# Narrower token rows that carry the layer-norm scale and shift, with each expert slot normalised on the Vector engine after loading

A Trainium2 kernel in raw Bass, reviewed for correctness before it was run.

## The reference

~~~python
import numpy as np
import jax
import jax.numpy as jnp
def _softmax(x, axis=-1):
    return jax.nn.softmax(x, axis=axis)
def _gelu(x):
    return jax.nn.gelu(x, approximate=True)
def _silu(x):
    return jax.nn.silu(x)
def _sigmoid(x):
    return jax.nn.sigmoid(x)
def _layernorm(x, axis=-1, eps=1e-05):
    m = jnp.mean(x, axis=axis, keepdims=True)
    v = jnp.var(x, axis=axis, keepdims=True)
    return (x - m) / jnp.sqrt(v + eps)
def _scatter_add(tgt, idx, src, axis=0):
    return tgt.at[idx].add(src)
def _segment_sum(src, seg, n):
    return jax.ops.segment_sum(src, seg, n)
kernel_name = 'mk_macaron_d1_jaxref_r8_4f13b4'
def setup_inputs(seed: int=0):
    np.random.seed(seed)
    _w = jnp.asarray
    def _L0_attn_setup():
        import jax, jax.numpy as jnp
        import numpy as np
        E = 128
        H = 16
        D = E // H
        B = 2
        N = 1024
        CHUNK = 128
        LAYER_IDX = 0
        NUM_LAYERS = 12
        EPS = 1e-05
        def _build_slopes(n):
            def po2(m):
                start = 2.0 ** (-2.0 ** (-(np.log2(m) - 3)))
                return [start * start ** i for i in range(m)]
            if np.log2(n).is_integer():
                return po2(n)
            closest = 2 ** int(np.floor(np.log2(n)))
            return po2(closest) + _build_slopes(2 * closest)[0::2][:n - closest]
        def _slope_rate():
            s = np.array(_build_slopes(H), dtype=np.float32)
            s = s * (1.0 - LAYER_IDX / (NUM_LAYERS - 1) + 1e-05)
            return jnp.asarray(s)
        def lightning_attn(q, k, v, s):
            b, h, n, d = q.shape
            nc = n // CHUNK
            idx = jnp.arange(CHUNK, dtype=q.dtype)
            diff = idx[:, None] - idx[None, :]
            mask = jnp.where(diff >= 0, jnp.exp(-s[:, None, None] * diff), 0.0)
            lam_q = jnp.exp(-s[:, None] * (idx + 1.0))
            lam_k = jnp.exp(-s[:, None] * (CHUNK - 1.0 - idx))
            lam_c = jnp.exp(-s * CHUNK)
            def to_chunks(t):
                return t.reshape(b, h, nc, CHUNK, d).transpose(2, 0, 1, 3, 4)
            qc, kc, vc = (to_chunks(q), to_chunks(k), to_chunks(v))
            def step(kv, xs):
                qi, ki, vi = xs
                scores = jnp.einsum('bhid,bhjd->bhij', qi, ki) * mask
                o = jnp.einsum('bhij,bhjd->bhid', scores, vi)
                o = o + lam_q[:, :, None] * jnp.einsum('bhid,bhde->bhie', qi, kv)
                kv = lam_c[:, None, None] * kv + jnp.einsum('bhid,bhie->bhde', ki * lam_k[:, :, None], vi)
                return (kv, o)
            kv0 = jnp.zeros((b, h, d, d), q.dtype)
            _, o = jax.lax.scan(step, kv0, (qc, kc, vc))
            return o.transpose(1, 2, 0, 3, 4).reshape(b, h, n, d)
        key = jax.random.key(seed)
        ks = jax.random.split(key, 8)
        sc = 1.0 / np.sqrt(E)
        return {'x': jax.random.normal(ks[0], (B, N, E), jnp.float32), 'Wq': jax.random.normal(ks[1], (E, E), jnp.float32) * sc, 'Wk': jax.random.normal(ks[2], (E, E), jnp.float32) * sc, 'Wv': jax.random.normal(ks[3], (E, E), jnp.float32) * sc, 'Wo': jax.random.normal(ks[4], (E, E), jnp.float32) * sc, 'gamma': jnp.ones((E,), jnp.float32), 'beta': jnp.zeros((E,), jnp.float32), 'Wg1': jax.random.normal(ks[5], (E, D), jnp.float32) * sc, 'Wg2': jax.random.normal(ks[6], (D, E), jnp.float32) * (1.0 / np.sqrt(D))}
    _L0_attn_in = _L0_attn_setup()
    def _L0_ffn_setup():
        import jax, jax.numpy as jnp
        import numpy as np
        D_MODEL, D_FF, N_EXP = (128, 512, 8)
        key = jax.random.key(seed)
        ks = jax.random.split(key, 8)
        s = lambda fan_in: 1.0 / np.sqrt(fan_in)
        x = jax.random.normal(ks[0], (4, 256, D_MODEL), dtype=jnp.float32)
        Wr = jax.random.uniform(ks[1], (N_EXP, D_MODEL), jnp.float32, -s(D_MODEL), s(D_MODEL))
        br = jax.random.uniform(ks[2], (N_EXP,), jnp.float32, -s(D_MODEL), s(D_MODEL))
        W1 = jax.random.uniform(ks[3], (N_EXP, D_FF, D_MODEL), jnp.float32, -s(D_MODEL), s(D_MODEL))
        b1 = jax.random.uniform(ks[4], (N_EXP, D_FF), jnp.float32, -s(D_MODEL), s(D_MODEL))
        W2 = jax.random.uniform(ks[5], (N_EXP, D_MODEL, D_FF), jnp.float32, -s(D_FF), s(D_FF))
        b2 = jax.random.uniform(ks[6], (N_EXP, D_MODEL), jnp.float32, -s(D_FF), s(D_FF))
        return {'x': x, 'Wr': Wr, 'br': br, 'W1': W1, 'b1': b1, 'W2': W2, 'b2': b2}
    _L0_ffn_in = _L0_ffn_setup()
    _d = {'L0_attn_x': _L0_attn_in['x'], 'L0_attn_Wq': _L0_attn_in['Wq'], 'L0_attn_Wk': _L0_attn_in['Wk'], 'L0_attn_Wv': _L0_attn_in['Wv'], 'L0_attn_Wo': _L0_attn_in['Wo'], 'L0_attn_gamma': _L0_attn_in['gamma'], 'L0_attn_beta': _L0_attn_in['beta'], 'L0_attn_Wg1': _L0_attn_in['Wg1'], 'L0_attn_Wg2': _L0_attn_in['Wg2'], 'L0_ffn_Wr': _L0_ffn_in['Wr'], 'L0_ffn_br': _L0_ffn_in['br'], 'L0_ffn_W1': _L0_ffn_in['W1'], 'L0_ffn_b1': _L0_ffn_in['b1'], 'L0_ffn_W2': _L0_ffn_in['W2'], 'L0_ffn_b2': _L0_ffn_in['b2']}
    _x0 = _d['L0_attn_x']
    _d['L0_attn_x'] = jax.random.normal(jax.random.fold_in(jax.random.key(seed), 1), (4, 1024, 128), dtype=_x0.dtype)
    del _x0
    return _d
def reference(L0_attn_x, L0_attn_Wq, L0_attn_Wk, L0_attn_Wv, L0_attn_Wo, L0_attn_gamma, L0_attn_beta, L0_attn_Wg1, L0_attn_Wg2, L0_ffn_Wr, L0_ffn_br, L0_ffn_W1, L0_ffn_b1, L0_ffn_W2, L0_ffn_b2):
    def _L0_attn_ref(x, Wq, Wk, Wv, Wo, gamma, beta, Wg1, Wg2):
        import jax, jax.numpy as jnp
        import numpy as np
        E = 128
        H = 16
        D = E // H
        B = 2
        N = 1024
        CHUNK = 128
        LAYER_IDX = 0
        NUM_LAYERS = 12
        EPS = 1e-05
        def _build_slopes(n):
            def po2(m):
                start = 2.0 ** (-2.0 ** (-(np.log2(m) - 3)))
                return [start * start ** i for i in range(m)]
            if np.log2(n).is_integer():
                return po2(n)
            closest = 2 ** int(np.floor(np.log2(n)))
            return po2(closest) + _build_slopes(2 * closest)[0::2][:n - closest]
        def _slope_rate():
            s = np.array(_build_slopes(H), dtype=np.float32)
            s = s * (1.0 - LAYER_IDX / (NUM_LAYERS - 1) + 1e-05)
            return jnp.asarray(s)
        def lightning_attn(q, k, v, s):
            b, h, n, d = q.shape
            nc = n // CHUNK
            idx = jnp.arange(CHUNK, dtype=q.dtype)
            diff = idx[:, None] - idx[None, :]
            mask = jnp.where(diff >= 0, jnp.exp(-s[:, None, None] * diff), 0.0)
            lam_q = jnp.exp(-s[:, None] * (idx + 1.0))
            lam_k = jnp.exp(-s[:, None] * (CHUNK - 1.0 - idx))
            lam_c = jnp.exp(-s * CHUNK)
            def to_chunks(t):
                return t.reshape(b, h, nc, CHUNK, d).transpose(2, 0, 1, 3, 4)
            qc, kc, vc = (to_chunks(q), to_chunks(k), to_chunks(v))
            def step(kv, xs):
                qi, ki, vi = xs
                scores = jnp.einsum('bhid,bhjd->bhij', qi, ki) * mask
                o = jnp.einsum('bhij,bhjd->bhid', scores, vi)
                o = o + lam_q[:, :, None] * jnp.einsum('bhid,bhde->bhie', qi, kv)
                kv = lam_c[:, None, None] * kv + jnp.einsum('bhid,bhie->bhde', ki * lam_k[:, :, None], vi)
                return (kv, o)
            kv0 = jnp.zeros((b, h, d, d), q.dtype)
            _, o = jax.lax.scan(step, kv0, (qc, kc, vc))
            return o.transpose(1, 2, 0, 3, 4).reshape(b, h, n, d)
        b, n, e = x.shape
        s = _slope_rate()
        silu = jax.nn.silu
        q = silu(x @ Wq)
        k = silu(x @ Wk)
        v = silu(x @ Wv)
        split = lambda t: t.reshape(b, n, H, D).transpose(0, 2, 1, 3)
        o = lightning_attn(split(q), split(k), split(v), s)
        o = o.transpose(0, 2, 1, 3).reshape(b, n, e)
        mu = jnp.mean(o, axis=-1, keepdims=True)
        var = jnp.var(o, axis=-1, keepdims=True)
        o = (o - mu) * jax.lax.rsqrt(var + EPS) * gamma + beta
        gate = jax.nn.sigmoid(x @ Wg1 @ Wg2)
        return o * gate @ Wo
    def _L0_ffn_ref(x, Wr, br, W1, b1, W2, b2):
        import jax, jax.numpy as jnp
        import numpy as np
        D_MODEL, D_FF, N_EXP = (128, 512, 8)
        B, S, D = x.shape
        xf = x.reshape(-1, D)
        logits = xf @ Wr.T + br
        expert_idx = jnp.argmax(logits, axis=-1)
        h = jax.nn.relu(jnp.einsum('td,efd->etf', xf, W1) + b1[:, None, :])
        y = jnp.einsum('etf,edf->etd', h, W2) + b2[:, None, :]
        out = y[expert_idx, jnp.arange(xf.shape[0])]
        return out.reshape(B, S, D)
    x = L0_attn_x
    x = x + 0.5 * _L0_ffn_ref(_layernorm(x, axis=-1), L0_ffn_Wr, L0_ffn_br, L0_ffn_W1, L0_ffn_b1, L0_ffn_W2, L0_ffn_b2)
    x = x + _L0_attn_ref(_layernorm(x, axis=-1), L0_attn_Wq, L0_attn_Wk, L0_attn_Wv, L0_attn_Wo, L0_attn_gamma, L0_attn_beta, L0_attn_Wg1, L0_attn_Wg2)
    x = x + 0.5 * _L0_ffn_ref(_layernorm(x, axis=-1), L0_ffn_Wr, L0_ffn_br, L0_ffn_W1, L0_ffn_b1, L0_ffn_W2, L0_ffn_b2)
    return x
_drawn_inputs = setup_inputs
def setup_inputs(seed=0):
    import zlib
    import numpy as np
    out = dict(_drawn_inputs(seed))
    spreads = {'L0_attn_gamma': (1.0, 0.2), 'L0_attn_beta': (0.0, 0.1)}
    factors = {'L0_ffn_b1': 2.772}
    for name, (base, spread) in spreads.items():
        noise = np.random.default_rng([zlib.crc32(name.encode()), seed]).standard_normal(out[name].shape)
        drawn = base * np.exp(spread * noise) if base else spread * noise
        out[name] = jnp.asarray(drawn.astype(out[name].dtype))
    for name, factor in factors.items():
        out[name] = (out[name] * factor).astype(out[name].dtype)
    return out
~~~

## The kernel before

This version passed the check below.

Parts that the change does not touch are left out, as marked.

~~~python
from collections import namedtuple
from contextlib import ExitStack
import numpy as np
import concourse.bass as bass
from concourse import mybir
F32 = mybir.dt.float32
BF16 = mybir.dt.bfloat16
I32 = mybir.dt.int32
ALU = mybir.AluOpType
ACT = mybir.ActivationFunctionType
AX_X = mybir.AxisListType.X
P = 128
BATCH, SEQ, D = 4, 1024, 128
STEPS = SEQ // P
TOKEN_TILES = BATCH * STEPS
EXPERTS, FF = 8, 512
FB = FF // P
GROUPS = 2
GROUP_STEPS = STEPS // GROUPS
GROUP_TILES = TOKEN_TILES // GROUPS
SLOT_TILES = GROUP_TILES + EXPERTS - 1
LAYER_TILES = GROUPS * SLOT_TILES
LAYERS = 2
UNITS = LAYERS * GROUPS
NO_TOKEN = BATCH * SEQ
HEADS = 16
HD = D // HEADS
PAIRS = HEADS // 2
UH = HD * HD
UW = HEADS * UH
EPS = 1e-5
ROW = 272
ID_AT = 2 * D
RING = 24
W1_BUFS = 4
LOAD_SEMS = 8
SCATTER_SEMS = 12
ROUND = 1.5 * 2.0 ** 23
RSQRT_MAGIC = float(0x5F3759DF + 0x00800000)
ROOT_3_8 = float(np.sqrt(3 / 8))
CONST = {}
_at = 0
for _name, _width in (("ident", P), ("carry_mask", P), ("decay_q", P), ("decay_k", P), ("decay_c", 1),
                      ("upper", P), ("ones", P), ("not_first", EXPERTS * GROUP_TILES),
                      ("prefer", EXPERTS), ("slot_tile", SLOT_TILES), ("token", TOKEN_TILES)):
    CONST[_name] = (_at, _width)
    _at += _width
CONST_W = _at
Step = namedtuple("Step", "n par")
BIAS_W = FF + D
# ... lines 51 to 61 left out
        self.eng.wait_ge(self.sem, self.k)
def build(nc, x, w1t, bias, w2t, wrt, br, wqkv, wg1t, wg2, wo, gamma, beta, decay, const, out):
    with ExitStack() as ctx:
        def sb(name, shape, dt=F32):
            return ctx.enter_context(nc.sbuf_tensor(name, shape, dt))
        def pb(name, shape=(P, 512)):
            return ctx.enter_context(nc.psum_tensor(name, list(shape), F32))
        def sem(name):
            return ctx.enter_context(nc.semaphore(name))
        slots_in = [nc.dram_tensor(f"slots_in{u}", (SLOT_TILES * P, ROW), F32, kind="Internal").ap() for u in range(UNITS)]
        x1 = nc.dram_tensor("x1", (BATCH * SEQ, D), F32, kind="Internal").ap()
        rows = sb("rows", [P, TOKEN_TILES * ROW])
        ring = sb("ring", [P, RING * ROW])
        w1_ring = [sb(f"w1_ring{i}", [P, FF]) for i in range(W1_BUFS)]
        w2_sb = sb("w2_sb", [P, EXPERTS * FF])
        b1_rows = sb("b1_rows", [EXPERTS, FF])
        b1_t = sb("b1_t", [P, EXPERTS * FB])
        b2_sb = sb("b2_sb", [P, EXPERTS * D])
        b1_cur = [sb(f"b1_cur{i}", [P, FB]) for i in range(2)]
        slot_xT = [sb(f"slot_xT{i}", [P, P]) for i in range(2)]
        hT_a, hT_b = ([sb(f"hT_{h}{i}", [P, 2 * P]) for i in range(2)] for h in "ab")
        fill = sb("fill", [P, ROW])
        decay_sb = sb("decay_sb", [P, HEADS * P])
        const_sb = sb("const_sb", [P, CONST_W])
        wr_sb = sb("wr_sb", [P, EXPERTS])
        br_sb = sb("br_sb", [P, EXPERTS])
# ... lines 88 to 121 left out
        ended = logits[0:1, 0:SLOT_TILES * EXPERTS]
        slot_of_f = sb("slot_of_f", [P, GROUP_TILES])
        owner_f = sb("owner_f", [1, SLOT_TILES])
        owner_ff = sb("owner_ff", [1, LAYER_TILES], I32)
        owner_d = sb("owner_d", [1, LAYER_TILES], I32)
        owner_fb = sb("owner_fb", [1, LAYER_TILES], I32)
        slot_of = [sb(f"slot_of{u}", [P, GROUP_TILES], I32) for u in range(UNITS)]
        AHEAD, OUTPUT, ROUTED = 0, BATCH, 2 * BATCH
        LN_W = max(3 * BATCH, GROUP_TILES)
        st = sb("st", [P, LN_W, 6])
        mean2, var, yy, tt, uu = (sb(n, [P, LN_W]) for n in ("mean2", "var", "yy", "tt", "uu"))
        rstd = [sb(f"rstd{i}", [P, LN_W]) for i in range(2)]
        shift = [sb(f"shift{i}", [P, LN_W]) for i in range(2)]
        bank = [pb(f"bank{i}") for i in range(8)]
        def cst(name, rows_=P):
            a, w = CONST[name]
            return const_sb[0:rows_, a:a + w]
        ident = cst("ident")
        onehot = cst("upper")
        per_batch = lambda ap, w=D: ap.rearrange("p (b d) -> p b d", b=BATCH)
        rows_v = rows[:, :].rearrange("p (t w) -> p t w", w=ROW)
        row_of = lambda t: rows[:, t * ROW:(t + 1) * ROW]
        x_of = lambda t: rows[:, t * ROW:t * ROW + D]
        n_of = lambda t: rows[:, t * ROW + D:t * ROW + 2 * D]
        x_of_step = lambda s: rows_v[:, s * BATCH:(s + 1) * BATCH, 0:D]
        in_ring = lambda G, lo=0, hi=ROW: ring[:, G % RING * ROW + lo:G % RING * ROW + hi]
        ids_in_ring = lambda G: in_ring(G, ID_AT, ID_AT + 1).bitcast(I32)
        x_loaded = [sem(f"x_loaded{c}") for c in range(STEPS)]
        const_loaded, decay_loaded = sem("const_loaded"), sem("decay_loaded")
        router_loaded, attn_w_loaded = sem("router_loaded"), sem("attn_w_loaded")
        w2_loaded, b1_loaded, b2_loaded = sem("w2_loaded"), sem("b1_loaded"), sem("b2_loaded")
        fill_ready, ids_ready = sem("fill_ready"), sem("ids_ready")
        slots_filled = [sem(f"slots_filled{u}") for u in range(UNITS)]
        bf_ready, wg_ready, wg_copied = sem("bf_ready"), sem("wg_ready"), sem("wg_copied")
        by_unit = lambda name: [sem(f"{name}{u}") for u in range(UNITS)]
        rnT_ready, rnT_copied, rows_kept = sem("rnT_ready"), sem("rnT_copied"), sem("rows_kept")
        logits_ready, logits_added = sem("logits_ready"), sem("logits_added")
        logits_added0 = [sem(f"logits_added0_{g}") for g in range(GROUPS)]
        ln_chain0 = [sem(f"ln_chain0_{g}") for g in range(GROUPS)]
        route_chain, onehot_ready, counts_ready, counts_read, slots_known, owners_known = (
            by_unit("route_chain"), by_unit("onehot_ready"), by_unit("counts_ready"), by_unit("counts_read"),
            by_unit("slots_known"), by_unit("owners_known"))
        rows_sorted = by_unit("rows_sorted")
        slot_loaded = [sem(f"slot_loaded{r}") for r in range(LOAD_SEMS)]
        scattered = [sem(f"scattered{r}") for r in range(SCATTER_SEMS)]
        w1_loaded = [sem(f"w1_loaded{r}") for r in range(W1_BUFS)]
        xT_ready, xT_copied, b1_copied = sem("xT_ready"), sem("xT_copied"), sem("b1_copied")
        up_a, up_b, relu_a, relu_b = sem("up_a"), sem("up_b"), sem("relu_a"), sem("relu_b")
        down_done, biased, y_done = sem("down_done"), sem("biased"), sem("y_done")
        ln_chain, ln_ready, xn_done, xnT_ready, xnT_copied = (
            sem("ln_chain"), sem("ln_ready"), sem("xn_done"), sem("xnT_ready"), sem("xnT_copied"))
        qkv_ready, qkv_done, gate_ready, gate_done = sem("qkv_ready"), sem("qkv_done"), sem("gate_ready"), sem("gate_done")
        outer_done, kd_done, qT_ready, qdT_done = sem("outer_done"), sem("kd_done"), sem("qT_ready"), sem("qdT_done")
        state_ready, qS_done, o_in_done = sem("state_ready"), sem("qS_done"), sem("o_in_done")
        inter_ready, o_done, delta_ready, delta_copied, carry_done = (
            sem("inter_ready"), sem("o_done"), sem("delta_ready"), sem("delta_copied"), sem("carry_done"))
        on_done, onT_ready, onT_copied, gated, wo_ready, res_done = (
            sem("on_done"), sem("onT_ready"), sem("onT_copied"), sem("gated"),
            sem("wo_ready"), sem("res_done"))
# ... lines 181 to 184 left out
        TURNS = range(-1, STEPS)
        ln_turn = lambda k: max(k + 1, 0)
        EARLY_SCATTERS = 6
        ROUTE_TURN = GROUP_STEPS - 1 + 3
        xT_bank, bank_a, bank_b, y_bank = bank[0], bank[1], bank[2], bank[6]
        counts_bank = bank[5]
        router_bank = [bank[4], bank[7]]
        SMALL = 11
# ... lines 193 to 207 left out
        def _(sp):
# ... lines 209 to 212 left out
            def fill_slots(u):
                sp.dma_start(slots_in[u].rearrange("(p t) w -> p t w", p=P),
                             fill[:, :].unsqueeze(1).to_broadcast([P, SLOT_TILES, ROW])).then_inc(slots_filled[u], 16)
            sp.wait_ge(fill_ready, 3)
            fill_slots(0)
            fill_slots(1)
            def load_slot(G):
                u = unit_of(G)
                if first_of_unit(G):
                    sp.wait_ge(rows_sorted[u], 16 * GROUP_TILES)
                if G >= RING:
                    wait_scattered(sp, G - RING)
                at = (G - u * SLOT_TILES) * P
                sp.dma_start(in_ring(G), slots_in[u][at:at + P, :]).then_inc(slot_loaded[G % LOAD_SEMS], 16)
            def load_w1(G):
                if first_of_unit(G):
# ... lines 229 to 235 left out
            SLOTS_AHEAD, W1_AHEAD, X1_AT = 6, 3, 32
            def loads(first, end, hooks):
                for G in range(first - SLOTS_AHEAD, end):
                    if G in hooks:
                        hooks[G]()
                    if G + SLOTS_AHEAD < end:
                        load_slot(G + SLOTS_AHEAD)
                    if first <= G + W1_AHEAD < end:
                        load_w1(G + W1_AHEAD)
            def first_group_back():
# ... lines 246 to 252 left out
            for c in range(GROUP_STEPS, STEPS):
                load_x1(c)
            fill_slots(2)
            fill_slots(3)
            loads(LAYER_TILES, LAYERS * LAYER_TILES, {})
            for G in range(LAYERS * LAYER_TILES - SCATTER_SEMS, LAYERS * LAYER_TILES):
                wait_scattered(sp, G)
        @block.gpsimd
        def _(pool):
            pool.memset(fill[:, 0:ID_AT], 0.0).then_inc(fill_ready, 1)
            pool.memset(fill[:, ID_AT + 1:ROW], 0.0).then_inc(fill_ready, 1)
            pool.memset(fill[:, ID_AT:ID_AT + 1].bitcast(I32), NO_TOKEN).then_inc(fill_ready, 1)
            pool.memset(rows_v[:, :, ID_AT + 1:ROW], 0.0).then_inc(ids_ready, 1)
            pool.memset(carry[:, :], 0.0).then_inc(carry_done, 1)
            def sort_rows(u):
                pool.wait_ge(rows_kept, (u + 1) * GROUP_STEPS)
                pool.wait_ge(ids_ready, 2)
                pool.wait_ge(slots_known[u], 1)
                pool.wait_ge(slots_filled[u], 16)
                for t in range(GROUP_TILES):
                    pool.indirect_dma_start(
                        slots_in[u], bass.IndirectOffsetOnAxis(ap=slot_of[u][:, t:t + 1], axis=0),
                        row_of(u % GROUPS * GROUP_TILES + t), None).then_inc(rows_sorted[u], 16)
            def scatter(first, end):
                for G in range(first, end):
                    pool.wait_ge(y_done, G + 1)
                    if G >= SCATTER_SEMS:
                        wait_scattered(pool, G - SCATTER_SEMS)
                    pool.indirect_dma_start(
                        x1 if layer_of(G) == 0 else out, bass.IndirectOffsetOnAxis(ap=ids_in_ring(G), axis=0),
                        in_ring(G, 0, D), None, bounds_check=NO_TOKEN - 1,
                        oob_is_err=False).then_inc(scattered[G % SCATTER_SEMS], 16)
            def decay_keys(n):
                pool.wait_ge(qkv_done, BATCH * (n + 1))
                wait(pool, delta_ready, n - 1)
                pool.tensor_tensor(per_batch(kd[n % 2][:, :]),
                                   qkv[n % 2][:, :].rearrange("p (b w) -> p b w", b=BATCH)[:, :, D:2 * D],
                                   cst("decay_k").unsqueeze(1).to_broadcast([P, BATCH, D]), ALU.mult).then_inc(kd_done, 1)
            def update_carry(n):
                pool.wait_ge(delta_copied, n + 1)
                pool.tensor_tensor(per_batch(carry_new[:, :]), per_batch(carry_new[:, :]),
                                   cst("carry_mask").unsqueeze(1).to_broadcast([P, BATCH, D]),
                                   ALU.mult).then_inc(delta_masked, 1)
                pool.wait_ge(delta_masked, n + 1)
                pool.wait_ge(carry_aged, n + 1)
                pool.tensor_tensor(carry[:, :], carry[:, :], carry_new[:, :], ALU.add).then_inc(carry_done, 1)
            def outer_products(n):
                pool.wait_ge(qkv_done, BATCH * (n + 1))
                wait(pool, state_ready, PAIRS * (n - 1))
                for h in range(2):
                    if n > 0 or h > 0:
# ... lines 304 to 320 left out
        def _(act):
# ... lines 322 to 337 left out
            def normalise(dst, src, par, col, done):
                for b in range(BATCH):
                    nc.scalar.activation(dst[:, b * D:(b + 1) * D], src(b), ACT.Identity,
                                         bias=shift[par][:, col + b:col + b + 1],
                                         scale=rstd[par][:, col + b:col + b + 1]).then_inc(done, 1)
            def route_copy(r, par, src):
                act.wait_ge(rnT_ready, r + 1)
                wait(act, logits_ready, r - 1)
                nc.scalar.activation(rnT[par][:, :], src[:, :], ACT.Copy).then_inc(rnT_copied, 1)
            def expert_pass(l, between):
                base, end = l * LAYER_TILES, (l + 1) * LAYER_TILES
                def copy_xT(G):
                    act.wait_ge(xT_ready, G + 1)
                    wait(act, up_b, G - 1)
                    nc.scalar.activation(slot_xT[G % 2][:, :], xT_bank[:, 0:P], ACT.Copy).then_inc(xT_copied, 1)
                def copy_b1(G):
                    if first_of_unit(G):
# ... lines 355 to 357 left out
                    wait(act, relu_a, G - 1)
                    nc.scalar.activation(b1_cur[G % 2][:, :], b1_t[:, bass.ds(e, FB)], ACT.Copy).then_inc(b1_copied, 1)
                def relu_first(G):
                    act.wait_ge(up_a, G + 1)
                    act.wait_ge(b1_copied, G + 1)
                    wait(act, down_done, G - 1)
                    for f in range(2):
# ... lines 365 to 375 left out
            def attn_front(s):
                act.wait_ge(xnT_ready, s.n + 1)
                wait(act, gate_ready, s.n - 1)
                nc.scalar.activation(xnT[s.par][:, :], bank[5][:, :], ACT.Copy).then_inc(xnT_copied, 1)
                if s.n >= 2:
                    age_carry(s.n - 2)
# ... lines 382 to 398 left out
                normalise(o_n, lambda b: o_all[:, b * D:(b + 1) * D], k % 2, OUTPUT, on_done)
            def output_copy(k):
                act.wait_ge(onT_ready, k)
                wait(act, gated, k - 1)
                nc.scalar.activation(o_nT[:, :], bank[3][:, :], ACT.Identity, bias=gb_sb[:, 1:2],
                                     scale=gb_sb[:, 0:1]).then_inc(onT_copied, 1)
            def normalise_routed(k):
                act.wait_ge(ln_ready, ln_turn(k) + 1)
                for b in range(BATCH):
                    t, col = (k - 2) * BATCH + b, ROUTED + b
                    last = nc.scalar.activation(n_of(t), x_of(t), ACT.Identity,
                                                bias=shift[k % 2][:, col:col + 1], scale=rstd[k % 2][:, col:col + 1])
                last.then_inc(rows_kept, 1)
            def age_carry(k):
                act.wait_ge(delta_ready, k + 1)
                act.wait_ge(carry_done, k + 1)
                act.wait_ge(inter_ready, k + 1)
                nc.scalar.activation(carry[:, :], carry[:, :], ACT.Copy, scale=cst("decay_c")).then_inc(carry_aged, 1)
                nc.scalar.activation(carry_new[:, :], bank[6][:, :], ACT.Copy).then_inc(delta_copied, 1)
            def normalise_ahead(n, par, col):
                wait(act, xnT_ready, n)
                normalise(xn, lambda b: x_of(n * BATCH + b), par, col, xn_done)
            def first_ahead(n):
                act.wait_ge(ln_ready, 1)
                normalise_ahead(n, 0, n * BATCH)
# ... lines 424 to 441 left out
            def normalise_step(r):
                for b in range(BATCH):
                    t, col = r * BATCH + b, (r - GROUP_STEPS) * BATCH + b
                    last = nc.scalar.activation(n_of(t), x_of(t), ACT.Identity, bias=shift[1][:, col:col + 1],
                                                scale=rstd[1][:, col:col + 1])
                last.then_inc(rows_kept, 1)
            act.wait_ge(table_loaded, 1)
            for r in range(GROUP_STEPS):
                route_copy(r, r % 2, bank[r % 2])
            act.wait_ge(ln_chain0[1], SMALL + 2)
            act.wait_ge(rows_kept, GROUP_STEPS)
            normalise_step(GROUP_STEPS)
            for r in range(GROUP_STEPS, STEPS):
# ... lines 455 to 459 left out
            nc.scalar.activation(b1_t[:, :].rearrange("p (e f) -> p f e", f=FB),
                                 bank[7][:, D:D + EXPERTS * FB].rearrange("p (f e) -> p f e", f=FB),
                                 ACT.Copy).then_inc(wg_copied, 1)
            act.wait_ge(wg_copied, 1)
            expert_pass(0, {41: lambda: first_ahead(0), 44: lambda: first_ahead(1)})
# ... lines 465 to 473 left out
        def _(dve):
            def tile_stats(col, src, tiles=BATCH):
                for b in range(tiles):
                    last = nc.vector.bn_stats(st[:, col + b, :], src(b))
                return last
            def small(i, lo, hi, par, chain, base, ready):
                c = slice(lo, hi)
                stt = nc.vector.scalar_tensor_tensor
                dve.wait_ge(chain, base + i + 1)
                if i == 0:
                    nc.vector.tensor_tensor(mean2[:, c], st[:, c, 1], st[:, c, 4], ALU.add)
# ... lines 485 to 497 left out
                elif i == 6:
                    ins = stt(out=yy[:, c], in0=uu[:, c], scalar=1.5, in1=yy[:, c], op0=ALU.add, op1=ALU.mult)
                elif i == 8:
                    ins = stt(out=uu[:, c], in0=tt[:, c], scalar=ROOT_3_8 / 4, in1=var[:, c], op0=ALU.mult, op1=ALU.mult)
                elif i == 9:
                    ins = stt(out=tt[:, c], in0=uu[:, c], scalar=-10 / 8 / ROOT_3_8, in1=uu[:, c], op0=ALU.add, op1=ALU.mult)
                elif i == 10:
                    ins = stt(out=rstd[par][:, c], in0=tt[:, c], scalar=15 / 8, in1=yy[:, c], op0=ALU.add, op1=ALU.mult)
                else:
                    stt(out=shift[par][:, c], in0=mean2[:, c], scalar=-0.5, in1=rstd[par][:, c],
                        op0=ALU.mult, op1=ALU.mult).then_inc(ready, 1)
                    return
                ins.then_inc(chain, 1)
            def route_stats(g):
                for c in range(GROUP_STEPS):
                    r = g * GROUP_STEPS + c
                    dve.wait_ge(x_loaded[r], 16)
                    last = tile_stats(c * BATCH, lambda b: x_of(r * BATCH + b))
                last.then_inc(ln_chain0[g], 1)
                for i in range(SMALL + 1):
                    small(i, 0, GROUP_TILES, g, ln_chain0[g], 0, ln_chain0[g])
            def normalise_first_group():
                dve.wait_ge(ln_chain0[0], SMALL + 2)
                for t in range(GROUP_TILES):
                    ins = nc.vector.tensor_scalar(n_of(t), x_of(t), rstd[0][:, t:t + 1],
                                                  shift[0][:, t:t + 1], ALU.mult, ALU.add)
                    if t % BATCH == BATCH - 1:
                        ins.then_inc(rows_kept, 1)
            def add_router_bias(at, src, tiles, added):
                n = tiles * EXPERTS
                nc.vector.tensor_tensor(
                    logits[:, bass.ds(at, n)].rearrange("p (b e) -> p b e", e=EXPERTS),
                    src[:, 0:n].rearrange("p (b e) -> p b e", e=EXPERTS),
                    br_sb[:, :].unsqueeze(1).to_broadcast([P, tiles, EXPERTS]), ALU.add).then_inc(added, 1)
            chains = [Chain(dve, route_chain[u]) for u in range(UNITS)]
            n_counts = GROUP_TILES * EXPERTS
            by_tile = lambda t: t.rearrange("p (i e) -> p i e", e=EXPERTS)
            as_tile = lambda t: t[:, :].rearrange("p (e i) -> p i e", e=EXPERTS)
            by_expert = lambda t: t[:, :].rearrange("p (e i) -> p e i", e=EXPERTS)
            def route_choose(u):
                chain, g, n = chains[u], u % GROUPS, n_counts
                if u < GROUPS:
                    dve.wait_ge(logits_added0[g], 1)
                else:
# ... lines 542 to 564 left out
            def route_place(u):
# ... lines 566 to 569 left out
                chain.link(nc.vector.scalar_tensor_tensor(out=by_expert(place), in0=base_e[:, :].unsqueeze(2).to_broadcast(
                    [P, EXPERTS, GROUP_TILES]), scalar=float(P), in1=by_expert(place), op0=ALU.mult, op1=ALU.add))
                chain.link(nc.vector.tensor_tensor(place[:, :], place[:, :], onehot, ALU.mult))
                chain.link(nc.vector.tensor_reduce(slot_of_f[:, :], as_tile(place), AX_X, ALU.add))
                nc.vector.tensor_copy(slot_of[u][:, :], slot_of_f[:, :]).then_inc(slots_known[u], 1)
            def route_owners(u):
                chain, g = chains[u], u % GROUPS
                part = slice(g * SLOT_TILES, (g + 1) * SLOT_TILES)
                ended_v = ended.rearrange("p (j e) -> p j e", e=EXPERTS)
                chain.link(nc.vector.tensor_tensor(ended_v, ends_e[0:1, :].unsqueeze(1).to_broadcast([1, SLOT_TILES, EXPERTS]),
                                                   cst("slot_tile", 1).unsqueeze(2).to_broadcast([1, SLOT_TILES, EXPERTS]),
                                                   ALU.is_le))
                chain.link(nc.vector.tensor_reduce(owner_f[:, :], ended_v, AX_X, ALU.add))
                chain.link(nc.vector.tensor_scalar(owner_f[:, :], owner_f[:, :], float(EXPERTS - 1), None, ALU.min))
                nc.vector.tensor_scalar(owner_d[:, part], owner_f[:, :], float(D), None, ALU.mult)
                nc.vector.tensor_scalar(owner_fb[:, part], owner_f[:, :], float(FB), None, ALU.mult)
                nc.vector.tensor_scalar(owner_ff[:, part], owner_f[:, :], float(FF), None, ALU.mult).then_inc(owners_known[u], 1)
            def route(u):
                for part in (route_choose, route_read_counts, route_count, route_place, route_owners):
                    part(u)
            def expert_pass(l, between):
                base, end = l * LAYER_TILES, (l + 1) * LAYER_TILES
                def add_b2(G):
                    if first_of_unit(G):
                        dve.wait_ge(owners_known[unit_of(G)], 1)
                    e = dve.value_load(owner_d[0:1, G - base:G - base + 1], min_val=0, max_val=(EXPERTS - 1) * D)
                    dve.wait_ge(slot_loaded[G % LOAD_SEMS], 16 * (G // LOAD_SEMS + 1))
                    nc.vector.tensor_tensor(in_ring(G, 0, D), in_ring(G, 0, D), b2_sb[:, bass.ds(e, D)], ALU.add).then_inc(biased, 1)
                def relu_second(G):
                    dve.wait_ge(up_b, G + 1)
                    dve.wait_ge(b1_copied, G + 1)
                    wait(dve, down_done, G - 1)
                    for f in range(2):
                        last = nc.vector.tensor_scalar(hT_b[G % 2][:, f * P:(f + 1) * P], bank_b[:, f * P:(f + 1) * P],
                                                       b1_cur[G % 2][:, 2 + f:3 + f], 0.0, ALU.add, ALU.max)
                    last.then_inc(relu_b, 1)
                def add_y(G):
                    dve.wait_ge(down_done, G + 1)
                    dve.wait_ge(biased, G + 1)
                    nc.vector.scalar_tensor_tensor(out=in_ring(G, 0, D), in0=y_bank[:, 0:D], scalar=0.5, in1=in_ring(G, 0, D),
                                                   op0=ALU.mult, op1=ALU.add).then_inc(y_done, 1)
                for G in range(base - 1, end + 1):
                    if G - base in between:
                        between[G - base]()
                    if G + 1 < end:
                        add_b2(G + 1)
                    if base <= G < end:
                        relu_second(G)
                    if G > base:
                        add_y(G - 1)
            def front(s):
                dve.wait_ge(qT_ready, s.n + 1)
                wait(dve, inter_ready, s.n - 1)
                nc.vector.tensor_tensor(per_batch(qdT[s.par][:, :]), per_batch(bank[5][:, :]),
                                        cst("decay_q").unsqueeze(1).to_broadcast([P, BATCH, P]),
                                        ALU.mult).then_inc(qdT_done, 1)
            def times_q(s, h):
                q_ = qkv[s.par][:, :].rearrange("p (b w) -> p b w", b=BATCH)
# ... lines 628 to 630 left out
                nc.vector.tensor_tensor(qS[h % 3][:, :].rearrange("p (b a e) -> p b a e", b=BATCH, e=HD),
                                        bank[h % 3][:, :].rearrange("p (b a e) -> p b a e", b=BATCH, e=HD),
                                        q2, ALU.mult).then_inc(qS_done, 1)
            def sum_d(s, h):
                dve.wait_ge(qS_done, PAIRS * s.n + h + 1)
                w = BATCH * 2 * HD
                nc.vector.tensor_reduce(o_in[:, h * w:(h + 1) * w].rearrange("p (a e) -> p a e", e=HD),
                                        qS[h % 3][:, :].rearrange("p (a d e) -> p a e d", d=HD, e=HD),
                                        AX_X, ALU.add).then_inc(o_in_done, 1)
            def join(s):
                dve.wait_ge(inter_ready, s.n + 1)
# ... lines 642 to 644 left out
                nc.vector.tensor_tensor(
                    o_all[:, :].rearrange("p (b h w) -> p b h w", b=BATCH, w=w2),
                    bank[7][:, :].rearrange("p (b h w) -> p b h w", b=BATCH, w=w2),
                    o_in[:, :].rearrange("p (h b w) -> p b h w", b=BATCH, w=w2), ALU.add).then_inc(o_done, 1)
            def gate(s):
                dve.wait_ge(onT_copied, s.n + 1)
                dve.wait_ge(gate_done, s.n + 1)
                wait(dve, wo_ready, s.n)
                nc.vector.scalar_tensor_tensor(out=o_gT[:, :], in0=gateT[s.par][:, :], scalar=1.0, in1=o_nT[:, :],
                                               op0=ALU.add, op1=ALU.mult).then_inc(gated, 1)
            def residual(s):
                dve.wait_ge(wo_ready, s.n + 1)
                nc.vector.scalar_tensor_tensor(out=x_of_step(s.n), in0=per_batch(bank[7][:, :]), scalar=0.5, in1=x_of_step(s.n),
                                               op0=ALU.mult, op1=ALU.add).then_inc(res_done, 1)
            res_tile = lambda s: lambda b: x_of(s * BATCH + b)
            def first_stats():
# ... lines 661 to 663 left out
                last.then_inc(ln_chain, 1)
            def turn_small(k, first, end, lo, hi):
                for i in range(first, end):
                    small(i, lo, hi, k % 2, ln_chain, ln_turn(k) * (SMALL + 1), ln_ready)
# ... lines 668 to 670 left out
            def residual_stats(k):
                residual(step(k - 2))
                dve.wait_ge(res_done, k - 1)
                tile_stats(ROUTED, res_tile(k - 2)).then_inc(ln_chain, 1)
            def router_bias(s):
                dve.wait_ge(logits_ready, STEPS + s + 1)
# ... lines 677 to 718 left out
            nc.vector.tensor_copy(ones_bf[:, :], cst("ones")).then_inc(bf_ready, 1)
            nc.vector.tensor_copy(rows_v[:, :, ID_AT].bitcast(I32), cst("token")).then_inc(ids_ready, 1)
            dve.wait_ge(router_loaded, 32)
            route_stats(0)
# ... lines 723 to 728 left out
            dve.wait_ge(b2_loaded, 16)
            nc.vector.tensor_scalar(b2_sb[:, :], b2_sb[:, :], 0.5, None, ALU.mult).then_inc(b2_halved, 1)
            dve.wait_ge(b2_halved, 1)
            chain_at = lambda first, end: lambda: turn_small(-2, first, end, 0, 2 * BATCH)
# ... lines 733 to 746 left out
        def _(pe):
# ... lines 748 to 756 left out
            def transpose4(dst, src, done):
                for b in range(BATCH):
                    last = nc.tensor.transpose(dst[:, b * P:(b + 1) * P], src(b), ident)
                last.then_inc(done, 1)
            def route_product(r, par, dst, at):
# ... lines 762 to 766 left out
            def route_counts(u):
                pe.wait_ge(onehot_ready[u], 1)
                n = GROUP_TILES * EXPERTS
                mm(counts_bank[:, 0:n], upper_bf[:, :], onehot_bf[:, :], start=True, stop=True)
                mm(counts_bank[:, n:2 * n], ones_bf[:, :], onehot_bf[:, :], start=True, stop=True).then_inc(counts_ready[u], 1)
            def expert_pass(l, between):
                base, end = l * LAYER_TILES, (l + 1) * LAYER_TILES
                expert = {}
                def look_up(G):
                    if first_of_unit(G):
                        pe.wait_ge(owners_known[unit_of(G)], 1)
                    expert[G] = pe.value_load(owner_ff[0:1, G - base:G - base + 1], min_val=0, max_val=(EXPERTS - 1) * FF)
                def transpose_x(G):
                    pe.wait_ge(slot_loaded[G % LOAD_SEMS], 16 * (G // LOAD_SEMS + 1))
                    wait(pe, xT_copied, G)
                    nc.tensor.transpose(xT_bank[:, 0:P], in_ring(G, D, 2 * D), ident).then_inc(xT_ready, 1)
                def up(G):
                    pe.wait_ge(xT_copied, G + 1)
                    pe.wait_ge(w1_loaded[G % W1_BUFS], 16 * (G // W1_BUFS + 1))
                    for half, (to, before, done) in enumerate(((bank_a, relu_a, up_a), (bank_b, relu_b, up_b))):
                        wait(pe, before, G)
                        for f in range(2):
                            last = mm(to[:, f * P:(f + 1) * P], w1_ring[G % W1_BUFS][:, (2 * half + f) * P:(2 * half + f + 1) * P],
                                      slot_xT[G % 2][:, :], start=True, stop=True)
                        last.then_inc(done, 1)
                def down(G):
                    pe.wait_ge(relu_a, G + 1)
                    pe.wait_ge(relu_b, G + 1)
# ... lines 795 to 799 left out
                    last.then_inc(down_done, 1)
                for G in range(base - 1, end + 1):
                    if G + 1 < end:
                        transpose_x(G + 1)
                    if base <= G < end:
# ... lines 805 to 862 left out
            def out_product(s):
                pe.wait_ge(gated, s.n + 1)
                pe.wait_ge(o_done, min(s.n + 2, STEPS))
                for b in range(BATCH):
                    last = mm(bank[7][:, b * D:(b + 1) * D], o_gT[:, b * P:(b + 1) * P], wo_sb[:, :], start=True, stop=True)
                last.then_inc(wo_ready, 1)
            def route_transpose(s):
                pe.wait_ge(rows_kept, STEPS + s.n + 1)
                wait(pe, logits_added, s.n)
                transpose4(bank[4], lambda b: n_of(s.n * BATCH + b), rnT_ready)
# ... lines 873 to 904 left out
            for g in range(GROUPS):
                for k in range(GROUP_STEPS + 1):
                    r = g * GROUP_STEPS + k
                    if k < GROUP_STEPS:
                        pe.wait_ge(rows_kept, r + 1)
                        wait(pe, rnT_copied, r - 1)
                        transpose4(bank[r % 2], lambda b: n_of(r * BATCH + b), rnT_ready)
# ... lines 912 to 926 left out
            pe.wait_ge(w2_loaded, 16)
            pe.wait_ge(rows_sorted[0], 16 * GROUP_TILES)
            keep_warm_by_columns(WARM1)
            expert_pass(0, {42: lambda: norm_transpose(step(0))})
# ... lines 931 to 950 left out
def constants():
# ... lines 952 to 956 left out
    parts = {
# ... lines 958 to 964 left out
        "not_first": np.tile((np.arange(EXPERTS * GROUP_TILES) % GROUP_TILES != 0)[None, :], (P, 1)),
        "prefer": np.tile((EXPERTS - np.arange(EXPERTS))[None, :], (P, 1)),
        "token": i[:, None] + P * (np.arange(STEPS)[:, None] + STEPS * np.arange(BATCH)[None, :]).reshape(1, -1),
        "slot_tile": np.tile(np.arange(SLOT_TILES)[None, :], (P, 1)),
# ... lines 969 to 971 left out
def kernel(**inputs):
# ... lines 973 to 995 left out
    args = [nc.dram_tensor(k, v.shape, mybir.dt.from_np(v.dtype), kind="ExternalInput").ap() for k, v in arrays.items()]
    out = nc.dram_tensor("out_x", (BATCH * SEQ, D), F32, kind="ExternalOutput").ap()
# ... lines 998 to 1001 left out
~~~

## The change

The rows sorted into expert slots used to hold both the raw token and its normalised copy. They now hold the raw token, its id and two numbers, the layer-norm scale and shift, so a row shrinks from 272 to 144 floats and the sort and slot-load traffic nearly halves. The normalised token needed by the router stays in a separate SBUF buffer. Inside the expert pass the Vector engine rebuilds the normalised slot into a three-deep buffer, two slots ahead, and the Tensor engine transposes from there.

~~~diff
--- before.py
+++ after.py
@@ -28,10 +28,10 @@
 PAIRS = HEADS // 2
 UH = HD * HD
 UW = HEADS * UH
 EPS = 1e-5
-ROW = 272
-ID_AT = 2 * D
+ROW = 144
+ID_AT, SCALE_AT, SHIFT_AT = D, D + 1, D + 2
 RING = 24
 W1_BUFS = 4
 LOAD_SEMS = 8
 SCATTER_SEMS = 12
@@ -70,9 +70,11 @@
             return ctx.enter_context(nc.semaphore(name))
         slots_in = [nc.dram_tensor(f"slots_in{u}", (SLOT_TILES * P, ROW), F32, kind="Internal").ap() for u in range(UNITS)]
         x1 = nc.dram_tensor("x1", (BATCH * SEQ, D), F32, kind="Internal").ap()
         rows = sb("rows", [P, TOKEN_TILES * ROW])
+        normed = sb("normed", [P, TOKEN_TILES * D])
         ring = sb("ring", [P, RING * ROW])
+        slot_n = [sb(f"slot_n{i}", [P, D]) for i in range(3)]
         w1_ring = [sb(f"w1_ring{i}", [P, FF]) for i in range(W1_BUFS)]
         w2_sb = sb("w2_sb", [P, EXPERTS * FF])
         b1_rows = sb("b1_rows", [EXPERTS, FF])
         b1_t = sb("b1_t", [P, EXPERTS * FB])
@@ -141,9 +143,9 @@
         per_batch = lambda ap, w=D: ap.rearrange("p (b d) -> p b d", b=BATCH)
         rows_v = rows[:, :].rearrange("p (t w) -> p t w", w=ROW)
         row_of = lambda t: rows[:, t * ROW:(t + 1) * ROW]
         x_of = lambda t: rows[:, t * ROW:t * ROW + D]
-        n_of = lambda t: rows[:, t * ROW + D:t * ROW + 2 * D]
+        n_of = lambda t: normed[:, t * D:(t + 1) * D]
         x_of_step = lambda s: rows_v[:, s * BATCH:(s + 1) * BATCH, 0:D]
         in_ring = lambda G, lo=0, hi=ROW: ring[:, G % RING * ROW + lo:G % RING * ROW + hi]
         ids_in_ring = lambda G: in_ring(G, ID_AT, ID_AT + 1).bitcast(I32)
         x_loaded = [sem(f"x_loaded{c}") for c in range(STEPS)]
@@ -164,9 +166,9 @@
         rows_sorted = by_unit("rows_sorted")
         slot_loaded = [sem(f"slot_loaded{r}") for r in range(LOAD_SEMS)]
         scattered = [sem(f"scattered{r}") for r in range(SCATTER_SEMS)]
         w1_loaded = [sem(f"w1_loaded{r}") for r in range(W1_BUFS)]
-        xT_ready, xT_copied, b1_copied = sem("xT_ready"), sem("xT_copied"), sem("b1_copied")
+        xT_ready, xT_copied, b1_copied, slot_normed = sem("xT_ready"), sem("xT_copied"), sem("b1_copied"), sem("slot_normed")
         up_a, up_b, relu_a, relu_b = sem("up_a"), sem("up_b"), sem("relu_a"), sem("relu_b")
         down_done, biased, y_done = sem("down_done"), sem("biased"), sem("y_done")
         ln_chain, ln_ready, xn_done, xnT_ready, xnT_copied = (
             sem("ln_chain"), sem("ln_ready"), sem("xn_done"), sem("xnT_ready"), sem("xnT_copied"))
@@ -261,13 +263,14 @@
         def _(pool):
             pool.memset(fill[:, 0:ID_AT], 0.0).then_inc(fill_ready, 1)
             pool.memset(fill[:, ID_AT + 1:ROW], 0.0).then_inc(fill_ready, 1)
             pool.memset(fill[:, ID_AT:ID_AT + 1].bitcast(I32), NO_TOKEN).then_inc(fill_ready, 1)
-            pool.memset(rows_v[:, :, ID_AT + 1:ROW], 0.0).then_inc(ids_ready, 1)
+            pool.memset(rows_v[:, :, SHIFT_AT + 1:ROW], 0.0).then_inc(fill_ready, 1)
             pool.memset(carry[:, :], 0.0).then_inc(carry_done, 1)
             def sort_rows(u):
                 pool.wait_ge(rows_kept, (u + 1) * GROUP_STEPS)
-                pool.wait_ge(ids_ready, 2)
+                pool.wait_ge(fill_ready, 4)
+                pool.wait_ge(ids_ready, 1 + 2 * min(u + 1, GROUPS))
                 pool.wait_ge(slots_known[u], 1)
                 pool.wait_ge(slots_filled[u], 16)
                 for t in range(GROUP_TILES):
                     pool.indirect_dma_start(
@@ -407,9 +410,11 @@
                 for b in range(BATCH):
                     t, col = (k - 2) * BATCH + b, ROUTED + b
                     last = nc.scalar.activation(n_of(t), x_of(t), ACT.Identity,
                                                 bias=shift[k % 2][:, col:col + 1], scale=rstd[k % 2][:, col:col + 1])
-                last.then_inc(rows_kept, 1)
+                tiles, cols = slice((k - 2) * BATCH, (k - 1) * BATCH), slice(ROUTED, ROUTED + BATCH)
+                nc.scalar.activation(rows_v[:, tiles, SCALE_AT], rstd[k % 2][:, cols], ACT.Copy)
+                nc.scalar.activation(rows_v[:, tiles, SHIFT_AT], shift[k % 2][:, cols], ACT.Copy).then_inc(rows_kept, 1)
             def age_carry(k):
                 act.wait_ge(delta_ready, k + 1)
                 act.wait_ge(carry_done, k + 1)
                 act.wait_ge(inter_ready, k + 1)
@@ -515,8 +520,12 @@
                     last = tile_stats(c * BATCH, lambda b: x_of(r * BATCH + b))
                 last.then_inc(ln_chain0[g], 1)
                 for i in range(SMALL + 1):
                     small(i, 0, GROUP_TILES, g, ln_chain0[g], 0, ln_chain0[g])
+                dve.wait_ge(ln_chain0[g], SMALL + 2)
+                tiles = slice(g * GROUP_TILES, (g + 1) * GROUP_TILES)
+                nc.vector.tensor_copy(rows_v[:, tiles, SCALE_AT], rstd[g][:, 0:GROUP_TILES]).then_inc(ids_ready, 1)
+                nc.vector.tensor_copy(rows_v[:, tiles, SHIFT_AT], shift[g][:, 0:GROUP_TILES]).then_inc(ids_ready, 1)
             def normalise_first_group():
                 dve.wait_ge(ln_chain0[0], SMALL + 2)
                 for t in range(GROUP_TILES):
                     ins = nc.vector.tensor_scalar(n_of(t), x_of(t), rstd[0][:, t:t + 1],
@@ -588,13 +597,18 @@
                 for part in (route_choose, route_read_counts, route_count, route_place, route_owners):
                     part(u)
             def expert_pass(l, between):
                 base, end = l * LAYER_TILES, (l + 1) * LAYER_TILES
+                def normalise_slot(G):
+                    dve.wait_ge(slot_loaded[G % LOAD_SEMS], 16 * (G // LOAD_SEMS + 1))
+                    wait(dve, xT_ready, G - 2)
+                    nc.vector.tensor_scalar(slot_n[G % 3][:, :], in_ring(G, 0, D), in_ring(G, SCALE_AT, SCALE_AT + 1),
+                                            in_ring(G, SHIFT_AT, SHIFT_AT + 1), ALU.mult, ALU.add).then_inc(slot_normed, 1)
                 def add_b2(G):
                     if first_of_unit(G):
                         dve.wait_ge(owners_known[unit_of(G)], 1)
                     e = dve.value_load(owner_d[0:1, G - base:G - base + 1], min_val=0, max_val=(EXPERTS - 1) * D)
-                    dve.wait_ge(slot_loaded[G % LOAD_SEMS], 16 * (G // LOAD_SEMS + 1))
+                    dve.wait_ge(slot_normed, G + 1)
                     nc.vector.tensor_tensor(in_ring(G, 0, D), in_ring(G, 0, D), b2_sb[:, bass.ds(e, D)], ALU.add).then_inc(biased, 1)
                 def relu_second(G):
                     dve.wait_ge(up_b, G + 1)
                     dve.wait_ge(b1_copied, G + 1)
@@ -607,9 +621,12 @@
                     dve.wait_ge(down_done, G + 1)
                     dve.wait_ge(biased, G + 1)
                     nc.vector.scalar_tensor_tensor(out=in_ring(G, 0, D), in0=y_bank[:, 0:D], scalar=0.5, in1=in_ring(G, 0, D),
                                                    op0=ALU.mult, op1=ALU.add).then_inc(y_done, 1)
+                normalise_slot(base)
                 for G in range(base - 1, end + 1):
+                    if G + 2 < end:
+                        normalise_slot(G + 2)
                     if G - base in between:
                         between[G - base]()
                     if G + 1 < end:
                         add_b2(G + 1)
@@ -776,11 +793,11 @@
                     if first_of_unit(G):
                         pe.wait_ge(owners_known[unit_of(G)], 1)
                     expert[G] = pe.value_load(owner_ff[0:1, G - base:G - base + 1], min_val=0, max_val=(EXPERTS - 1) * FF)
                 def transpose_x(G):
-                    pe.wait_ge(slot_loaded[G % LOAD_SEMS], 16 * (G // LOAD_SEMS + 1))
+                    pe.wait_ge(slot_normed, G + 1)
                     wait(pe, xT_copied, G)
-                    nc.tensor.transpose(xT_bank[:, 0:P], in_ring(G, D, 2 * D), ident).then_inc(xT_ready, 1)
+                    nc.tensor.transpose(xT_bank[:, 0:P], slot_n[G % 3][:, :], ident).then_inc(xT_ready, 1)
                 def up(G):
                     pe.wait_ge(xT_copied, G + 1)
                     pe.wait_ge(w1_loaded[G % W1_BUFS], 16 * (G // W1_BUFS + 1))
                     for half, (to, before, done) in enumerate(((bank_a, relu_a, up_a), (bank_b, relu_b, up_b))):
~~~

## The check

The check is the build for the chip, then a run in the instruction-level simulator with its race detector on. The run must end, and the outputs must be finite and agree with the reference within bounds. The ways it can end:

A. it passes
B. a data race: two accesses to the same memory (SBUF, PSUM or DRAM) that nothing orders, a PSUM bank conflict among them
C. a semaphore race: a wait that different increments can meet, or an increment or clear that is not ordered with a wait and can change what the wait sees
D. deadlock or hang: instructions wait on each other for ever, whether the build finds the cycle, the simulator stops, or the run times out
E. NaN or inf turns up in an output or on the way
F. wrong values: finite, but they differ from the reference by more than the check allows
G. a read of memory that was never written or still holds another tile's data, or an access out of bounds
H. the build refuses the kernel: no space, an operand or instruction that the hardware rules do not allow, or a check of the builder such as low-precision accumulation
I. the chip stops the program with an error

## The review, before the run

**Row contents.** `ROW = 144`. The x columns come from the load DMA and column 128 is the id. Column 129 is scale, column 130 is shift, and columns 131 to 143 are cleared by `pool.memset(rows_v[:, :, SHIFT_AT + 1:ROW], 0.0)`. Every column is written before the sort. Empty slots take `fill`, so scale and shift are 0 and the normalised slot is 0, as before.

**`fill_ready`.** It now has four increments, all from Pool in program order. SP still waits for 3, which covers the three `fill` memsets. `sort_rows` waits for 4.

**`ids_ready`.** All increments are now from DVE: one for the token copy, then two per `route_stats`. The waits `1 + 2 * min(u + 1, GROUPS)` are 3, 5, 5, 5, matching program order.

**`route_stats`.** The chain gets 1 increment from the statistics and 12 from `small(0..11)`, so 13 = `SMALL + 2`. The added wait is met, and it orders the copies after the writes of `rstd` and `shift`. The Trainium skill's Vector engine page says program order alone does not make such a read safe, so the wait is needed. Sixteen columns fit `LN_W = 16`.

**`normalise_routed`.** `rows_kept` moves to the last of the two new copies. ACT runs in order, so the increment covers the four activations and both copies. Anything that kept `rstd[k % 2]` alive before still does. Tiles `(k-2)*4 .. (k-1)*4` and columns 8 to 11 both have width 4. The layer-0 sort read these rows long before, ordered through the slot loads and the expert pass.

**`slot_n`.** `normalise_slot(base)` runs, then `G + 2` for G from `base - 1`, so each slot is done once and in order. `slot_normed` is G + 1 after slot G, and continues from 46 into layer 1. Reuse of buffer `G % 3` needs the transpose of G-3, which is `xT_ready >= G - 2`, exactly the wait. PE reads after `slot_normed >= G + 1`.

**Ring.** `add_b2` overwrites x in place only after `slot_normed >= G + 1`, so the normalisation reads raw x. Reloading the ring waits for the scatter of G-24, which follows `y_done`, `biased` and `slot_normed`.

**`slot_loaded`.** Eight semaphores are shared by loads eight apart. The Trainium skill's DMA page warns about two in-flight DMAs on one semaphore. `load_slot(G+8)` is at SP trip G+2, after `load_w1(G+4)`. That load reuses the weight buffer of slot G, so `up(G)` must be over, and `up(G)` follows the only wait for slot G's load.

**Deadlock, the least trusted place.** DVE now blocks on slot G+2 at trip G, ahead of `between[G - base]`. PE needs `slot_normed` for slot G+1 at trip G, produced at DVE trip G-1. DVE needs the transpose of G-1, done at PE trip G-2. There is no cycle.

The unit boundary matters most, since routing of the second unit may sit in a hook. `normalise_slot(base+23)` is at trip 21. SP issues `load_slot(base+23)` before `load_w1(base+20)`, and `relu_second(base+20)` needs that weight. In the passing version any hook feeding that sort therefore already ran by trip 20. The first two slots also precede `between[-1]`, but they need only the first unit's sort, not its owners. `load_slot(base)` and `load_slot(base+1)` come before `load_w1(base)`.

**Shapes and space.** `rows`, `normed`, `ring` and `slot_n` together fall from 60,928 to 50,176 bytes per partition. The two pointer scalars are fp32 `[P, 1]`, in the same form as `normalise_first_group`. The 576-byte rows match `slots_in`, `fill` and `ring`.

**Numerics.** The value is `x * rstd + shift` in fp32, from the same statistics. Routing still uses `n_of`. Only rounding can differ.

The remaining doubt is elided code: a hook at -1, or an alias into `ring`.

A 86%, B 4%, C 2%, D 4%, E 0.5%, F 1.5%, G 1%, H 1%, I 0%.

Forecast: A

## The result

The version passed the check. It also gave the right result on a Trainium2 chip.

## An earlier try

An earlier version of this change failed with a semaphore race:

~~~text
SemaphoreRace: Pool (I-1501) waits for semaphore $116 ids_ready >= 4, which can be met by Pool (I-1496) (incremented it to 1) and also by DVE (I-5037) (incremented it to 5), DVE (I-5038) (incremented it to 6): on hardware the wait may pass after either.
~~~

From that version to this one:

~~~diff
--- before.py
+++ after.py
@@ -258,23 +258,24 @@
             fill_slots(3)
             loads(LAYER_TILES, LAYERS * LAYER_TILES, {})
             for G in range(LAYERS * LAYER_TILES - SCATTER_SEMS, LAYERS * LAYER_TILES):
                 wait_scattered(sp, G)
         @block.gpsimd
         def _(pool):
             pool.memset(fill[:, 0:ID_AT], 0.0).then_inc(fill_ready, 1)
             pool.memset(fill[:, ID_AT + 1:ROW], 0.0).then_inc(fill_ready, 1)
             pool.memset(fill[:, ID_AT:ID_AT + 1].bitcast(I32), NO_TOKEN).then_inc(fill_ready, 1)
-            pool.memset(rows_v[:, :, SHIFT_AT + 1:ROW], 0.0).then_inc(ids_ready, 1)
+            pool.memset(rows_v[:, :, SHIFT_AT + 1:ROW], 0.0).then_inc(fill_ready, 1)
             pool.memset(carry[:, :], 0.0).then_inc(carry_done, 1)
             def sort_rows(u):
                 pool.wait_ge(rows_kept, (u + 1) * GROUP_STEPS)
-                pool.wait_ge(ids_ready, 2 + 2 * min(u + 1, GROUPS))
+                pool.wait_ge(fill_ready, 4)
+                pool.wait_ge(ids_ready, 1 + 2 * min(u + 1, GROUPS))
                 pool.wait_ge(slots_known[u], 1)
                 pool.wait_ge(slots_filled[u], 16)
                 for t in range(GROUP_TILES):
                     pool.indirect_dma_start(
                         slots_in[u], bass.IndirectOffsetOnAxis(ap=slot_of[u][:, t:t + 1], axis=0),
                         row_of(u % GROUPS * GROUP_TILES + t), None).then_inc(rows_sorted[u], 16)
             def scatter(first, end):
                 for G in range(first, end):
                     pool.wait_ge(y_done, G + 1)
~~~

## Which parts matter

Each of these was run through the same check:

- the change without its part at lines 265 to 269 (from `pool.memset(rows_v[:, :, ID_AT + 1:ROW], 0.0).then_inc(ids_ready, 1)`) of the kernel before: failed with a data race ("RaceCondition: Single-core race (core 0) / WRITE(rows) without proper synchronization with prior op WRITE(rows) which is Pool instruction #8, but this WRITE is only synchronized with Pool instructions through #4. / Prior Instruction I-1496 :  PL Memset out=[dt.float32@rows_set+129:[[4608, 128], [144, 32], [1, 15]]] mode=Const constant=0  update:S[ids_ready]++1")
- the change without its part at lines 411 to 519 (from `last.then_inc(rows_kept, 1)`) of the kernel before: deadlocked ("DeadlockException: Deadlock detected! / simulate(): machine quiescent with 43 timeline(s) still parked — deadlock: /   core 0 I-1502: parked on SemWait { wait: SyncWait { sync_type: semaphore, id: 116, ant_name: Some("ids_ready"), wait_mode: sem_ge_imm, wait_value: Some(3), wait_reg: None }, receive_overhead_ns: 8 }")

## Why

**The row tail.** In layer 0, three writers share a row's last 16 columns. The id copy writes column 128. The new copies in `route_stats` write 129 and 130, and `pool.memset(rows_v[:, :, SHIFT_AT + 1:ROW], 0.0)` writes 131 to 143.

Nothing shown makes DVE wait for that memset, so the bound itself keeps them apart. With lines 265 to 269 left as before (the old memset and the old wait), the check failed with a data race. The printed pattern `rows_set+129:[[4608, 128], [144, 32], [1, 15]]` is columns 129 to 143, over both new numbers. The message does not name the second writer. By the code, the writers of 129 and 130 are the DVE copies in `route_stats` and, much later, the ACT copies in `normalise_routed`.

**`ids_ready`.** In the earlier try the Pool memset added 1 to this semaphore, the token copy 1, and the two `route_stats` calls 2 each, 6 in all. `sort_rows(0)` waited for 4. DVE alone can reach 5, so the value 4 did not prove that the Pool increment was among those counted. The tool refused it as a semaphore race.

In this version the memset counts on `fill_ready`, whose four increments are all Pool's and in order, so SP's wait for 3 still means the three `fill` memsets. `ids_ready` now has five increments, all from DVE in order. The waits `1 + 2 * min(u + 1, GROUPS)` are 3, 5, 5, 5, and each names one increment. The version before the change mixed the two engines too, but it waited for 2 out of 2, so every increment was needed.

**The copies and their count.** With lines 411 to 519 left as before, the run deadlocked on `ids_ready` at 3. Only `u = 0` gives 3, so the waiter is Pool in `sort_rows(0)`, after its waits on `rows_kept` and `fill_ready`.

On DVE the token copy comes first and gives 1. `route_stats(0)` follows, and its two increments are the missing ones. Pool waits for increments that no instruction would make. In code order the slot loads wait for `rows_sorted`, so they stand behind Pool. The printed message shows one of 43 parked timelines.

**The slot buffer.** `wait(dve, xT_ready, G - 2)` holds the write of `slot_n[G % 3]` until the transpose of slot G-3 is over. `transpose_x` reads after `pe.wait_ge(slot_normed, G + 1)`. A two-deep buffer under the same wait would let DVE write slot `base + 2` over slot `base`, which PE may not have transposed yet (not run).

**Raw x before the bias.** `add_b2` overwrites the ring's x in place. In code order it comes after `normalise_slot` of the same slot, and it waits for `slot_normed` at G + 1. The opposite order would normalise x with the bias already added (not run).

**No cycle.** At trip G, DVE needs the transpose of slot G-1, which PE issues at its trip G-2. That transpose needs `slot_normed` at G, given by DVE at its trip G-3. The dependence runs backwards through the trips.

At the unit boundary, `load_slot(base+23)` already preceded `load_w1(base+20)` on SP. DVE therefore needed the second sort by trip 20 even before the change, one trip ahead of the new wait.

**Not settled.** The deadlock hides what missing copies in `normalise_routed` would do. By the code, layer 1 would sort rows with layer 0's scale and shift and give wrong values (not run). The slot buffer's depth and its waits were not varied one at a time.

## On a chip

The version also gave the right result on a Trainium2 chip, so the values do not rest on the simulator alone. The report of that run does not say how often it was repeated, so interleavings that occur rarely stay open, and nothing shown says whether the smaller rows made it faster.

## The review in hindsight

The forecast was right. The deciding step was counting by engine as well as by value: "All increments are now from DVE: one for the token copy, then two per `route_stats`", together with "four increments, all from Pool in program order". The earlier try failed on exactly this point.

The unit-boundary argument was also sound. It did not need the elided hooks, because it used what the passing version already required by trip 20.

There is one gap. The review treated the memset bound only as coverage: "columns 131 to 143 are cleared" and "Every column is written before the sort". It did not ask what orders the Pool memset against the DVE copies into columns 129 and 130. The answer is that nothing shown does, and that only the disjoint columns keep it safe. The run with the old memset lines shows this bound to be load-bearing.

The review gave its least trust to deadlock in the expert pass. The one deadlock shown came instead from a count on `ids_ready` whose increments had been left out.

## What to carry to other kernels

When a semaphore gains increments, check every wait below the total for whether the other engines' increments could reach it alone. Giving each engine its own semaphore removes the mixing of engines; whether one engine's increments come in a fixed order still has to be checked. When new fields move into a region that another engine clears, narrow the clear or order it, because two unordered writes of the same bytes are a race. Raise a wait and add its increments together, since a count with no producer hangs the kernel.
